# A change to a kernel

A Trainium2 kernel in raw Bass. Each change is traced through the code before it is run; then its result is given, and at the end why.

## The inputs

From the reference program:

~~~python
kernel_name = 'mk_xattn_ffn_d1_seqx_r4_e438a9'
~~~

The reference program's inputs, by name, type and shape:

~~~text
x: float32 [8, 512, 256]
ctx_1024: float32 [8, 512, 256]
L0_xattn_Wq: float32 [256, 256]
L0_xattn_bq: float32 [256]
L0_xattn_Wk: float32 [256, 256]
L0_xattn_bk: float32 [256]
L0_xattn_Wv: float32 [256, 256]
L0_xattn_bv: float32 [256]
L0_xattn_gamma: float32 [256]
L0_xattn_beta: float32 [256]
L0_ffn_gate_w: float32 [8, 256]
L0_ffn_expert_w: float32 [8, 256, 256]
~~~

## The kernel

This version passes the check below. Parts that the changes do not touch are left out, as marked.

~~~python
from contextlib import ExitStack
import concourse.bass as bass
from concourse import mybir
P = 128
F32 = mybir.dt.float32
F32R = mybir.dt.float32r
BF16 = mybir.dt.bfloat16
ALU = mybir.AluOpType
ACT = mybir.ActivationFunctionType
AX_X = mybir.AxisListType.X
H = 16
EPS = 1e-5
Q_BLOCKS = (1, 0, 1, 0, 0, 2)
K_BLOCKS = (0, 1, 1, 0, 2, 0)
Q_STORED = (1, 0, 2)
K_STORED = (2, 0, 1, 0)
Q_PAIRS = (0, 0, 1)
K_PAIRS = (1, 2, 0)
NBLK = len(Q_BLOCKS)
def xattn_ffn_kernel(nc: bass.Bass, x, ctxT, WqT, bq, WkT, bk, WvT, bv, gamma, beta, gateT, expertT, identity_in, out):
    B, S, D = x.shape
    DH = D // H
    TT = S // P
    KC = D // P
    E = gateT.shape[1]
    HG = 4
    NG = H // HG
    GALL = B * NG
    HH = H // KC
    ROWS = NBLK * DH
    SROWS = ROWS + 3
    NT = B * TT
    LOADS = 16
    with ExitStack() as ctx:
        def sb(name, shape, dt=F32):
            return ctx.enter_context(nc.sbuf_tensor(name, shape, dt))
        def sem(name):
            return ctx.enter_context(nc.semaphore(name))
        identity = sb("identity", [P, P])
        w_offset = nc.sbuf_base + (-nc.sbuf_base) % 32
        weights = sb("weights", [P, 3, KC, D])
        wk, wv, wq = [weights[:, i] for i in range(3)]
        bias_q = sb("bias_q", [P, KC])
        bias_k = sb("bias_k", [P, KC])
        bias_v = sb("bias_v", [P, D])
        gamma_bc = sb("gamma_bc", [P, D])
        beta_bc = sb("beta_bc", [P, D])
        tiny = sb("tiny", [P, 1])
        zeros = sb("zeros", [P, 32])
        eps = sb("eps", [P, 1])
        rank_weight = sb("rank_weight", [P, E])
        normed = sb("normed", [P, NT, D])
        NE = E * D + E
        v_offset = nc.sbuf_base + (-nc.sbuf_base) % 32
        v_flat = sb("v_all", [P, 2 * KC * NE])
        v_all = v_flat[:, 0:B * TT * D].rearrange("p (b t d) -> p b t d", b=B, t=TT)
        experts = v_flat[:, 0:KC * NE].rearrange("p (c n) -> p c n", c=KC)
        experts_hi = sb("experts_hi", [P, KC, NE], F32R)
        experts_lo = nc.alloc_sbuf_tensor_at("experts_lo", [P, KC, NE], F32R,
                                             offset=v_offset + 4 * KC * NE)
        xfT_hi = sb("xfT_hi", [P, 2, KC, P], F32R)
        xfT_lo = sb("xfT_lo", [P, 2, KC, P], F32R)
        work_offset = nc.sbuf_base + (-nc.sbuf_base) % 32
        work = sb("work", [P, 16384])
        q_op = sb("q_op", [P, H, S], BF16)
        k_op = sb("k_op", [P, H, S], BF16)
        v_aug = sb("v_aug", [P, 2, TT, HG, 2 * DH])
        zT = sb("zT", [P, 2, S])
        zt = sb("zt", [P, 2, DH, 2 * DH])
        z_sb = sb("z_sb", [P, 2, DH, DH])
        row_max = sb("row_max", [P, 2, 32])
        maxT = sb("maxT", [P, 2, 32])
        shift = sb("shift", [P, 2, 32])
        recip = sb("recip", [P, 2, DH])
        shift_parts = sb("shift_parts", [P, 2, 3, 32], BF16)
        shift_rest = sb("shift_rest", [P, 2, 32])
        bn = sb("bn", [P, 2, TT, 6])
        mv = sb("mv", [P, 2, TT, 2])
        std = sb("std", [P, 2, TT])
        rstd = sb("rstd", [P, 2, TT])
        ps = ctx.enter_context(nc.psum_tensor("ps", [P, 8, 512], F32))
        off = [0]
        def take(n):
            off[0] += n
            return work[:, off[0] - n:off[0]]
        x_in = [take(TT * D).rearrange("p (t d) -> p t d", t=TT) for _ in range(2)]
        ctx_in = [take(KC * S).rearrange("p (c s) -> p c s", c=KC) for _ in range(2)]
        def over_work(name, shape):
            n = shape[0] * shape[1]
            take(n)
            return nc.alloc_sbuf_tensor_at(name, [P] + shape, F32R, offset=work_offset + 4 * (off[0] - n))[:, :, :]
        xnT_hi = over_work("xnT_hi", [KC, S])
        xnT_lo = over_work("xnT_lo", [KC, S])
        wk_hi, wv_hi = [t[:, :, :, :].rearrange("p j c s -> p (j c s)").rearrange("p (c o) -> p c o", c=KC) for t in (xfT_hi, xfT_lo)]
        wq_hi = over_work("wq_hi", [KC, D])
        xn = [take(TT * D).rearrange("p (t d) -> p t d", t=TT),
# ... lines 97 to 101 left out
            "p (i j c s) -> p i j c s", i=2, j=2, c=KC)
        ctx_hi = [ctx_halves[:, 0, j] for j in range(2)]
        ctx_lo = [ctx_halves[:, 1, j] for j in range(2)]
        off[0] = 8192
        parts = [take(2 * 3 * KC * S // 2).bitcast(BF16).rearrange("p (q a m s) -> p q a m s", q=2, a=3, m=KC)
                 for _ in range(2)]
        rest = take(2 * KC * S).rearrange("p (q m s) -> p q m s", q=2, m=KC)
        probs = work[:, :].rearrange("p (g h k q) -> p g h k q", g=2, h=HG, k=TT)
        q_free, k_free = [t[:, 0:2 * HG, :].rearrange("p h s -> p (h s)").bitcast(F32) for t in (q_op, k_op)]
        x_res = [q_free[:, i * D:(i + 1) * D] for i in (0, 1)]
        u = [q_free[:, i * D:(i + 1) * D] for i in (2, 3)]
        x1 = [q_free[:, i * D:(i + 1) * D] for i in (4, 5)]
        xf = [q_free[:, i * D:(i + 1) * D] for i in (6, 7)]
        even = [k_free[:, i * D:(i + 1) * D] for i in (0, 1)]
        odd = [k_free[:, i * D:(i + 1) * D] for i in (2, 3)]
        result = [k_free[:, i * D:(i + 1) * D] for i in (4, 5)]
        smalls = k_free[:, 6 * D:7 * D]
        scaled = [work[:, i * D:(i + 2) * D].rearrange("p (e d) -> p e d", e=2) for i in (0, 2)]
        best = smalls[:, 0:1]
        tied = smalls[:, 8:8 + E]
        first = smalls[:, 16:17]
        chosen = [smalls[:, i:i + E] for i in (24, 32)]
        op_scr = nc.dram_tensor("op_scr", [B, 2, KC, len(K_STORED) * DH, HH * S], BF16, kind="Internal").ap()
        sh_scr = nc.dram_tensor("sh_scr", [2, 3, P, 32], BF16, kind="Internal").ap()
        x_b = x.rearrange("b (t p) d -> b p t d", p=P)
        ctxT_b = ctxT.rearrange("b (c p) s -> b p c s", p=P)
        x_t = x.rearrange("b (t p) d -> (b t) p d", p=P)
        out_t = out.rearrange("b (t p) d -> (b t) p d", p=P)
        wk_in = sem("wk_in")
        wv_in = sem("wv_in")
        wq_in = sem("wq_in")
        identity_loaded = sem("identity_loaded")
        bias_k_in = sem("bias_k_in")
        bias_q_in = sem("bias_q_in")
        bias_v_in = sem("bias_v_in")
        affine_in = sem("affine_in")
        w_high = sem("w_high")
        w_low = sem("w_low")
        consts_set = sem("consts_set")
        ones_set = sem("ones_set")
        x_loaded = [sem(f"x_loaded{j}") for j in range(2)]
        ctx_loaded = [sem(f"ctx_loaded{j}") for j in range(2)]
        ctx_high = sem("ctx_high")
        ctx_low = sem("ctx_low")
        var_done = sem("var_done")
        stats_step = sem("stats_step")
        std_done = sem("std_done")
        rstd_done = sem("rstd_done")
        xn_done = sem("xn_done")
        xn_kept = sem("xn_kept")
        xT_ready = sem("xT_ready")
        xnT_high = sem("xnT_high")
        xnT_low = sem("xnT_low")
        k_ready = sem("k_ready")
# ... lines 156 to 163 left out
        STORES = (len(Q_STORED) * LOADS, len(K_STORED) * LOADS)
        op_loaded = [sem(f"op_loaded{g}") for g in range(NG)]
        OP_LOADS = (len(Q_PAIRS) + len(K_PAIRS)) * LOADS
# ... lines 167 to 184 left out
        y_done = sem("y_done")
        experts_in = sem("experts_in")
        x_res_in = [sem(f"x_res_in{j}") for j in range(2)]
        experts_cut = sem("experts_cut")
        experts_ready = sem("experts_ready")
        e_stats = sem("e_stats")
        e_var = sem("e_var")
        e_std = sem("e_std")
        e_rstd = sem("e_rstd")
        u_done = sem("u_done")
        u_gamma = sem("u_gamma")
        u_beta = sem("u_beta")
        x1_done = sem("x1_done")
        xf_done = sem("xf_done")
        even_set = sem("even_set")
        xfT_ready = sem("xfT_ready")
        xfT_high = sem("xfT_high")
        xfT_low = sem("xfT_low")
        gate_ready = sem("gate_ready")
        best_done = sem("best_done")
        expert_ready = sem("expert_ready")
        mix_done = sem("mix_done")
        scaled_done = sem("scaled_done")
        sum_done = sem("sum_done")
        out_stored = [sem(f"out_stored{j}") for j in range(2)]
        EARLY = 3
        MIX = E - 2
        block = ctx.enter_context(nc.Block())
        def carry_wait_dve():
            nc.vector.memset(tiny[:, 0:1], 0.0)
        known = lambda v: isinstance(v, int)
        ST_BANKS = (0, 1, 7)
        ST_BATCH = NG * HG * TT
        def st_bank(n):
            return ps[:, ST_BANKS[n % 3], :]
        def st_before(n):
            return n - 2 if n >= 3 else max(m for m in range(-ST_BATCH, 0) if (m + ST_BATCH) % 3 == n % 3) + 1
        def mx_bank(G, n):
            if known(G) and G == 0:
                first = 2 if n == 0 or n % 2 else 0
            else:
                first = 4 - 2 * (n % 2)
            return ps[:, first:first + 2, :]
        ZT_BANK = 6
        def for_batches(eng, body):
            body(0)
            with eng.Fori(1, B - 1) as b:
                body(b)
            body(B - 1)
        @block.sync
        def _(sp):
            def load_x(n, j):
                sp.dma_start(x_in[j], x_b[n]).then_inc(x_loaded[j], LOADS)
            def load_ctx(n, j):
                sp.dma_start(ctx_in[j], ctxT_b[n]).then_inc(ctx_loaded[j], LOADS)
            def over_rows(vector):
                return vector.rearrange("(a d) -> a d", a=1).broadcast_to([P, D])
            sp.dma_start(wk, WkT.rearrange("(c p) o -> p c o", p=P)).then_inc(wk_in, LOADS)
            load_ctx(0, 0)
            load_x(0, 0)
            sp.dma_start(identity[:, :], identity_in).then_inc(identity_loaded, LOADS)
            sp.dma_start(bias_k[:, :], bk).then_inc(bias_k_in, LOADS)
            sp.dma_start(wv, WvT.rearrange("(c p) o -> p c o", p=P)).then_inc(wv_in, LOADS)
            sp.dma_start(bias_v[:, :], over_rows(bv)).then_inc(bias_v_in, LOADS)
            sp.dma_start(wq, WqT.rearrange("(c p) o -> p c o", p=P)).then_inc(wq_in, LOADS)
            sp.dma_start(bias_q[:, :], bq).then_inc(bias_q_in, LOADS)
            load_ctx(1, 1)
            load_x(1, 1)
            sp.dma_start(gamma_bc[:, :], over_rows(gamma)).then_inc(affine_in, LOADS)
            sp.dma_start(beta_bc[:, :], over_rows(beta)).then_inc(affine_in, LOADS)
            def store_parts(n, j, side):
                sp.wait_ge(lo_done[side], n + 1)
                sp.wait_ge(mid_done[side], n + 1)
                for i, part in reversed(list(enumerate((Q_STORED, K_STORED)[side]))):
                    sp.dma_start(op_scr[n, side, :, DH * i:DH * (i + 1), :].rearrange("m r (h s) -> (r h) m s", s=S),
                                 parts[j][:, side, part, :, :]).then_inc(op_stored[side][j], LOADS)
            def phase1(p):
                for j in range(2):
                    n = 2 * p + j
                    if not (known(n) and n + 2 >= B):
                        sp.wait_ge(ctx_high, n + 1)
                        sp.wait_ge(ctx_low, n + 1)
                        load_ctx(n + 2, j)
                        sp.wait_ge(xn_done, n + 1)
                        load_x(n + 2, j)
                    if not (known(n) and n == 0):
# ... lines 271 to 274 left out
            def load_op(b, g):
                m, h0 = g * HG // HH, g * HG % HH
                for side, dst, pairs in ((0, q_op, Q_PAIRS), (1, k_op, K_PAIRS)):
                    for i, start in enumerate(pairs):
                        sp.dma_start(dst[2 * DH * i:2 * DH * (i + 1), HG * g:HG * (g + 1), :],
                                     op_scr[b, side, m, DH * start:DH * (start + 2), h0 * S:(h0 + HG) * S].rearrange(
                                         "r (h s) -> r h s", s=S)).then_inc(op_loaded[g], LOADS)
# ... lines 282 to 290 left out
                                     sh_scr[g % 2, part:part + 1].rearrange("x (a c) r -> x c a r", a=4)[:, 0:HG * TT, :, :]
                                     ).then_inc(sh_loaded[g % 2], LOADS)
            phase1(0)
            with sp.Fori(1, B // 2 - 1) as p:
                phase1(p)
            for side in range(2):
                sp.wait_ge(op_stored[side][0], STORES[side])
            load_op(0, 0)
            phase1(B // 2 - 1)
            load_shift(0, 0, True)
            store_parts(B - 1, 1, 0)
            for j in range(2):
                for side in range(2):
                    sp.wait_ge(op_stored[side][j], STORES[side] * (B // 2))
            def phase2(b):
                if known(b) and b == B - 1:
                    sp.wait_ge(v_aug_done, NG * (B - 1))
                    sp.dma_start(experts[:, :, 0:E * D], expertT.rearrange("(c p) n -> p c n", p=P)).then_inc(experts_in, LOADS)
                    sp.dma_start(experts[:, :, E * D:NE], gateT.rearrange("(c p) e -> p c e", p=P)).then_inc(experts_in, LOADS)
                for g in range(NG):
                    G = NG * b + g
                    if not (known(G) and G + 3 >= GALL):
                        if not (known(G) and G == 0):
                            sp.wait_ge(st_ready, HG * TT * G)
                        load_op(b + (g + 3) // NG, (g + 3) % NG)
                    if not (known(G) and G + 1 >= GALL):
                        load_shift(G + 1, (g + 1) % NG, True)
            for_batches(sp, phase2)
            sp.wait_ge(st_ready, HG * TT * (GALL - 2))
            for j in range(2):
                sp.dma_start(x_res[j], x_t[j]).then_inc(x_res_in[j], LOADS)
            for j in range(2):
                sp.wait_ge(x1_done, j + 1)
                sp.dma_start(x_res[j], x_t[2 + j]).then_inc(x_res_in[j], LOADS)
            def phase3(pair, last):
                for j in range(2):
                    T = 2 * pair + j
                    if not last:
                        sp.wait_ge(x1_done, T + 3)
                        sp.dma_start(x_res[j], x_t[T + 4]).then_inc(x_res_in[j], LOADS)
                    sp.wait_ge(sum_done, 3 * (T + 1))
                    sp.dma_start(out_t[T], result[j]).then_inc(out_stored[j], LOADS)
# ... lines 333 to 339 left out
        def _(pool):
            nc.gpsimd.memset(eps[:, :], EPS).then_inc(consts_set, 1)
            nc.gpsimd.memset(zeros[:, :], 0.0).then_inc(consts_set, 1)
            nc.gpsimd.memset(row_max[:, :, :], 0.0).then_inc(consts_set, 1)
# ... lines 344 to 347 left out
            def low_ctx(n, j, p):
                pool.wait_ge(ctx_loaded[j], LOADS * (p + 1))
                pool.wait_ge(ctx_high, n + 1)
                if not (known(n) and n < 2):
                    pool.wait_ge(v_ready, n - 1)
                nc.gpsimd.tensor_tensor(ctx_lo[j], ctx_in[j], ctx_hi[j].bitcast(F32), ALU.subtract).then_inc(ctx_low, 1)
            def low_shift(G, i):
                pool.wait_ge(sh_hi, G + 1)
                pool.wait_ge(shift_set, G + 1)
                nc.gpsimd.tensor_tensor(shift_rest[:, i, :], shift[:, i, :], shift_parts[:, i, 0, :],
                                        ALU.subtract).then_inc(sh_rest, 1)
                pool.wait_ge(sh_rest, G + 1)
                nc.gpsimd.tensor_tensor(shift_parts[:, i, 1, :], shift_rest[:, i, :], zeros[:, :], ALU.add).then_inc(sh_mid, 1)
                pool.wait_ge(sh_mid, G + 1)
                nc.gpsimd.tensor_tensor(shift_parts[:, i, 2, :], shift_rest[:, i, :], shift_parts[:, i, 1, :],
                                        ALU.subtract).then_inc(sh_lo, 1)
            def low_part(n, j, side):
                pool.wait_ge(mid_done[side], n + 1)
                pool.wait_ge(rest_done[side], KC * (n + 1))
                nc.gpsimd.tensor_tensor(parts[j][:, side, 2, :, :], rest[:, side, :, :], parts[j][:, side, 1, :, :],
                                        ALU.subtract).then_inc(lo_done[side], 1)
# ... lines 369 to 372 left out
            def phase1(p):
                for j in range(2):
                    n = 2 * p + j
                    if not (known(n) and n + 1 >= B):
                        low_ctx(n + 1, 1 - j, p + j)
                    if not (known(n) and n == 0):
                        low_part(n - 1, 1 - j, 0)
                    low_part(n, j, 1)
# ... lines 381 to 388 left out
            def add_z(G, tile, i):
                pool.wait_ge(recip_done, G + 1)
                nc.gpsimd.tensor_tensor(z_sb[:, i, :, :], zt[:, i, :, 0:DH],
                                        recip[:, i, :].rearrange("p (c a) -> p c a", a=1).broadcast_to([P, DH, DH]),
                                        ALU.mult).then_inc(z_done, 1)
                pool.wait_ge(z_done, G + 1)
                y = normed[:, tile, :].rearrange("p (c d) -> p c d", d=DH)
                nc.gpsimd.tensor_tensor(y, y, z_sb[:, i, :, :], ALU.add).then_inc(y_done, 1)
            def phase2(b):
                for g in range(NG):
                    G = NG * b + g
                    if not (known(G) and G < 2):
                        pool.wait_ge(pv_done, G - 1)
                    nc.gpsimd.tensor_copy(v_aug[:, g % 2, :, :, 0:DH],
                                          v_all[:, b, :, HG * DH * g:HG * DH * (g + 1)].rearrange("p t (h d) -> p t h d", d=DH)
                                          ).then_inc(v_aug_done, 1)
                    if not (known(G) and G + 1 >= GALL):
                        low_shift(G + 1, (g + 1) % 2)
                    if not (known(G) and G < 2):
                        add_z(G - 2, G - 2, g % 2)
            for_batches(pool, phase2)
            def start_sum(T, j):
                pool.wait_ge(xf_done, T + 1)
                if not (known(T) and T < 2):
                    pool.wait_ge(sum_done, 3 * (T - 1))
                nc.gpsimd.tensor_tensor(even[j], x1[j], xf[j], ALU.add).then_inc(even_set, 1)
            def make_x1(T, j, p):
                pool.wait_ge(u_done, T + 1)
                nc.gpsimd.tensor_tensor(u[j], u[j], gamma_bc[:, :], ALU.mult).then_inc(u_gamma, 1)
                pool.wait_ge(u_gamma, T + 1)
                nc.gpsimd.tensor_tensor(u[j], u[j], beta_bc[:, :], ALU.add).then_inc(u_beta, 1)
                pool.wait_ge(u_beta, T + 1)
                pool.wait_ge(x_res_in[j], LOADS * (p + 1))
                if not (known(T) and T < 2):
                    pool.wait_ge(xf_done, T - 1)
                nc.gpsimd.tensor_tensor(x1[j], u[j], x_res[j], ALU.add).then_inc(x1_done, 1)
            def finish_sum(T, j, p):
                pool.wait_ge(mix_done, MIX * (T + 1))
                nc.gpsimd.tensor_tensor(even[j], even[j], odd[j], ALU.add).then_inc(sum_done, 1)
                for e in range(2):
                    pool.wait_ge(scaled_done, 2 * T + e + 1)
                    pool.wait_ge(sum_done, 3 * T + e + 1)
                    if e == 1 and not (known(T) and T < 2):
                        pool.wait_ge(out_stored[j], LOADS * p)
                    nc.gpsimd.tensor_tensor((even, result)[e][j], even[j], scaled[j][:, e, :], ALU.add).then_inc(sum_done, 1)
# ... lines 434 to 438 left out
            def phase3(p):
                for j in range(2):
                    T = 2 * p + j
                    if not (known(T) and T + 1 >= NT):
                        start_sum(T + 1, 1 - j)
                    if not (known(T) and T + 3 >= NT):
                        make_x1(T + 3, 1 - j, p + 1 + j)
                    if known(T) and T == 0:
                        add_z(GALL - 1, GALL - 1, 1)
                    finish_sum(T, j, p)
# ... lines 449 to 454 left out
        def _(act):
            act.wait_ge(consts_set, 1)
            def take_std(n, j):
                act.wait_ge(var_done, n + 1)
                nc.scalar.activation(std[:, j, :], mv[:, j, :, 1], ACT.Sqrt, bias=eps[:, 0:1]).then_inc(std_done, 1)
            def high_parts(n, j, p, side, ready, bank, bias):
                act.wait_ge(ready, n + 1)
                if not (known(p) and p == 0):
                    act.wait_ge(op_stored[side][j], STORES[side] * p)
                for m in range(KC):
                    nc.scalar.activation(parts[j][:, side, 0, m, :], ps[:, bank + m, :], ACT.Identity,
                                         bias=bias[:, m:m + 1]).then_inc(hi_done[side], 1)
            def middle_part(n, j, side):
                act.wait_ge(rest_done[side], KC * (n + 1))
                nc.scalar.activation(parts[j][:, side, 1, :, :], rest[:, side, :, :], ACT.Copy).then_inc(mid_done[side], 1)
            def high_shift(G, i):
                act.wait_ge(maxT_ready, G + 1)
                if not (known(G) and G < 2):
                    act.wait_ge(sh_stored, LOADS * (G - 1))
                nc.scalar.activation(shift_parts[:, i, 0, :], maxT[:, i, :], ACT.Copy, scale=-1.0).then_inc(sh_hi, 1)
                nc.scalar.activation(shift[:, i, :], maxT[:, i, :], ACT.Copy, scale=-1.0).then_inc(shift_set, 1)
            def high_ctx(n, j, p):
                act.wait_ge(ctx_loaded[j], LOADS * (p + 1))
                if not (known(n) and n < 2):
                    act.wait_ge(v_ready, n - 1)
                nc.scalar.activation(ctx_hi[j], ctx_in[j], ACT.Copy).then_inc(ctx_high, 1)
            act.wait_ge(wk_in, LOADS)
            nc.scalar.activation(wk_hi, wk, ACT.Copy).then_inc(w_high, 1)
            high_ctx(0, 0, 0)
            take_std(0, 0)
            act.wait_ge(wv_in, LOADS)
            nc.scalar.activation(wv_hi, wv, ACT.Copy).then_inc(w_high, 1)
            act.wait_ge(wq_in, LOADS)
            nc.scalar.activation(wq_hi, wq, ACT.Copy).then_inc(w_high, 1)
            act.wait_ge(bias_k_in, LOADS)
            act.wait_ge(bias_q_in, LOADS)
            def phase1(p):
                for j in range(2):
                    n = 2 * p + j
                    last = known(n) and n == B - 1
                    if not last:
                        high_ctx(n + 1, 1 - j, p + j)
                    high_parts(n, j, p, 1, k_ready, 4, bias_k)
                    act.wait_ge(xT_ready, n + 1)
                    nc.scalar.activation(xnT_hi, ps[:, 0:KC, :], ACT.Copy).then_inc(xnT_high, 1)
                    if not last:
                        take_std(n + 1, 1 - j)
# ... lines 502 to 504 left out
                    act.wait_ge(xn_done, n + 1)
                    nc.scalar.activation(normed[:, bass.ds(TT * n, TT), :], xn[j], ACT.Copy).then_inc(xn_kept, 1)
                    high_parts(n, j, p, 0, q_ready, 4 if last else 2, bias_q)
            phase1(0)
# ... lines 509 to 513 left out
            def e_take_std(r, n=2):
                act.wait_ge(e_var, r + 1)
                if not (known(r) and r == 0):
                    act.wait_ge(e_rstd, r)
                nc.scalar.activation(std[:, 0, 0:n], mv[:, 0, 0:n, 1], ACT.Sqrt, bias=eps[:, 0:1]).then_inc(e_std, 1)
            def take_zT(G, i):
                act.wait_ge(pv_done, G + 1)
                if not (known(G) and G < 2):
                    act.wait_ge(zt_done, G - 1)
                elif G == 0:
                    act.wait_ge(xn_kept, B)
                nc.scalar.activation(zT[:, i, :], ps[:, ZT_BANK, :], ACT.Copy).then_inc(zT_done, 1)
            def phase2(b):
                for g in range(NG):
                    G = NG * b + g
                    for h in range(HG):
                        for kt in range(TT):
                            n = HG * TT * G + TT * h + kt
                            act.wait_ge(st_ready, n + 1)
                            if h == 0 and kt == 0 and known(G) and G == 1:
                                for side in range(2):
                                    for j in range(2):
                                        act.wait_ge(op_stored[side][j], STORES[side] * (B // 2))
                            if h == 0 and kt == 0 and not (known(G) and G < 2):
                                act.wait_ge(pv_done, G - 1)
                            nc.scalar.activation(probs[:, g % 2, h, kt, :], st_bank(TT * (HG * g + h) + kt), ACT.Exp).then_inc(exp_done, 1)
                            if h == 1 and kt == 0 and not (known(G) and G + 1 >= GALL):
                                high_shift(G + 1, (g + 1) % 2)
                    if not (known(G) and G < 1):
                        take_zT(G - 1, (g + 1) % 2)
                    if known(G) and G == GALL - 3:
                        e_take_std(0, EARLY)
            for_batches(act, phase2)
            def take_xfT(T, j):
                act.wait_ge(xfT_ready, T + 1)
                if not (known(T) and T < 2):
                    act.wait_ge(expert_ready, (E // 2) * (T - 1))
                nc.scalar.activation(xfT_hi[:, j, :, :], ps[:, 4, 0:D].rearrange("p (c s) -> p c s", c=KC), ACT.Copy).then_inc(xfT_high, 1)
            def scale_last(T, j):
                act.wait_ge(best_done, 4 * (T + 1))
                if not (known(T) and T < 2):
                    act.wait_ge(sum_done, 3 * (T - 1))
                act.wait_ge(expert_ready, (E // 2) * (T + 1))
                for e in range(2):
                    nc.scalar.activation(scaled[j][:, e, :], ps[:, E // 2 - 1, e * D:(e + 1) * D], ACT.Copy,
                                         scale=chosen[j][:, MIX + e:MIX + e + 1]).then_inc(scaled_done, 1)
            e_take_std(1)
            take_xfT(0, 0)
            take_zT(GALL - 1, 1)
            def phase3(p):
                for j in range(2):
                    T = 2 * p + j
                    if not (known(T) and T + 1 >= NT):
                        e_take_std(T + 2)
                        take_xfT(T + 1, 1 - j)
                    scale_last(T, j)
            phase3(0)
            with act.Fori(1, NT // 2 - 1) as p:
                phase3(p)
            phase3(NT // 2 - 1)
        @block.vector
        def _(dve):
            def batch_stats(n, j, p):
                dve.wait_ge(x_loaded[j], LOADS * (p + 1))
                for t in range(TT):
                    nc.vector.bn_stats(bn[:, j, t, :], x_in[j][:, t, :]).then_inc(stats_step, 1)
                dve.wait_ge(stats_step, TT * (n + 1))
                carry_wait_dve()
                for t in range(TT):
                    ins = nc.vector.bn_aggr(mv[:, j, t, :], bn[:, j, t, :])
                ins.then_inc(var_done, 1)
            def norm_batch(n, j):
                dve.wait_ge(std_done, n + 1)
                nc.vector.reciprocal(rstd[:, j, :], std[:, j, :]).then_inc(rstd_done, 1)
                dve.wait_ge(rstd_done, n + 1)
                dve.wait_ge(var_done, n + 1)
                if not (known(n) and n < 2):
                    dve.wait_ge(xT_ready, n - 1)
                    dve.wait_ge(xn_kept, n - 1)
                for t in range(TT):
                    ins = nc.vector.tensor_scalar(xn[j][:, t, :], x_in[j][:, t, :], mv[:, j, t, 0:1], rstd[:, j, t:t + 1],
                                                  ALU.subtract, ALU.mult)
                ins.then_inc(xn_done, 1)
            def take_rest(n, j, side, bank, bias):
                if not (known(n) and n == 0):
                    dve.wait_ge(lo_done[side], n)
                    dve.wait_ge(mid_done[side], n)
                for m in range(KC):
                    dve.wait_ge(hi_done[side], KC * n + m + 1)
                    nc.vector.scalar_tensor_tensor(rest[:, side, m, :], ps[:, bank + m, :], bias[:, m:m + 1],
                                                   parts[j][:, side, 0, m, :], ALU.add, ALU.subtract).then_inc(rest_done[side], 1)
            def row_maxima(G, i, unit):
                dve.wait_ge(scores_ready, 2 * HG * G + unit + 1)
                nc.vector.reduce_max(row_max[:, i, 2 * unit:2 * unit + 2], mx_bank(G, unit), AX_X).then_inc(max_done, 1)
            def transpose_max(G, i):
                dve.wait_ge(max_done, 2 * HG * (G + 1))
                if not (known(G) and G < 2):
                    dve.wait_ge(shift_set, G - 1)
                nc.vector.transpose(maxT[:, i, :], row_max[:, i, :]).then_inc(maxT_ready, 1)
            def low_weight(i, w, w_hi, w_lo):
                dve.wait_ge(w_high, i + 1)
                nc.vector.tensor_tensor(w_lo, w, w_hi.bitcast(F32), ALU.subtract).then_inc(w_low, 1)
# ... lines 616 to 626 left out
            def phase1(p):
                for j in range(2):
                    n = 2 * p + j
                    last = known(n) and n == B - 1
                    def first_max(*units):
                        if last:
                            for unit in units:
                                row_maxima(0, 0, unit)
# ... lines 635 to 643 left out
                    dve.wait_ge(xnT_high, n + 1)
                    nc.vector.tensor_tensor(xnT_lo, ps[:, 0:KC, :], xnT_hi.bitcast(F32), ALU.subtract).then_inc(xnT_low, 1)
                    first_max(1)
                    if not last:
                        norm_batch(n + 1, 1 - j)
                    dve.wait_ge(v_ready, n + 1)
                    for i in range(2):
                        ins = nc.vector.tensor_tensor(v_all[:, n, 2 * i:2 * i + 2, :],
                                                      ps[:, 6 + i, :].rearrange("p (t d) -> p t d", t=2),
                                                      bias_v[:, :].rearrange("p (a d) -> p a d", a=1).broadcast_to([P, 2, D]), ALU.add)
                    ins.then_inc(v_done, 1)
                    first_max(2, 3, 4)
                    if last:
# ... lines 657 to 663 left out
            def token_major(G, i):
                dve.wait_ge(zT_done, G + 1)
                if not (known(G) and G < 2):
                    dve.wait_ge(z_done, G - 1)
                nc.vector.transpose(zt[:, i, :, :], zT[:, i, :].rearrange("p (a c) -> p c a", c=DH)).then_inc(zt_done, 1)
                dve.wait_ge(zt_done, G + 1)
                nc.vector.reciprocal(recip[:, i, :], zt[:, i, :, DH]).then_inc(recip_done, 1)
# ... lines 671 to 673 left out
            def gather_stats(slots, count):
                dve.wait_ge(e_stats, count)
                carry_wait_dve()
                for i in slots:
                    ins = nc.vector.bn_aggr(mv[:, 0, i, :], bn[:, 0, i, :])
                ins.then_inc(e_var, 1)
            def invert_std(r, n):
                dve.wait_ge(e_std, r + 1)
                nc.vector.reciprocal(rstd[:, 0, 0:n], std[:, 0, 0:n]).then_inc(e_rstd, 1)
            def apply_norm(i, T, j, slot):
                if i == 0:
                    if not (known(T) and T < 2):
                        dve.wait_ge(x1_done, T - 1)
                elif not (known(T) and T < 2):
                    dve.wait_ge(even_set, T - 1)
                    dve.wait_ge(xfT_ready, T - 1)
                nc.vector.tensor_scalar((u, xf)[i][j], source[i](T, j), mv[:, 0, slot, 0:1], rstd[:, 0, slot:slot + 1],
                                        ALU.subtract, ALU.mult).then_inc((u_done, xf_done)[i], 1)
# ... lines 692 to 703 left out
                    apply_norm(i, *t, i)
            def phase2(b):
                for g in range(NG):
                    G = NG * b + g
                    for unit in range(2 * HG):
                        if not (known(G) and G + 2 >= GALL):
                            row_maxima(G + 2, g % 2, unit)
                        if unit == 0 and not (known(G) and G + 1 >= GALL):
                            transpose_max(G + 1, (g + 1) % 2)
                        if unit == 2 and not (known(G) and G < 2):
                            token_major(G - 2, g % 2)
                    if known(G) and G == GALL - 4:
                        dve.wait_ge(y_done, EARLY)
                        for T in range(EARLY):
                            nc.vector.bn_stats(bn[:, 0, T, :], normed[:, T, :]).then_inc(e_stats, 1)
                        gather_stats(range(EARLY), EARLY)
                    if known(G) and G == GALL - 2:
                        dve.wait_ge(experts_in, 2 * LOADS)
                        nc.vector.tensor_copy(experts_hi[:, :, :], experts).then_inc(experts_cut, 1)
                        invert_std(0, EARLY)
                        dve.wait_ge(e_rstd, 1)
                        dve.wait_ge(st_ready, HG * TT * (GALL - 2))
                        apply_norm(0, 0, 0, 0)
                        apply_norm(0, 1, 1, 1)
            for_batches(dve, phase2)
            dve.wait_ge(experts_cut, 1)
            dve.wait_ge(v_aug_done, GALL)
            nc.vector.tensor_tensor(experts_lo[:, :, :], experts, experts_hi[:, :, :].bitcast(F32), ALU.subtract).then_inc(experts_ready, 1)
            def choose(T, j, step):
                score = ps[:, 5, D - E:D]
                if step == 0:
                    dve.wait_ge(gate_ready, T + 1)
                    nc.vector.reduce_max(best, score, AX_X).then_inc(best_done, 1)
                elif step == 1:
                    dve.wait_ge(best_done, 4 * T + 1)
                    nc.vector.scalar_tensor_tensor(tied, score, best, rank_weight[:, :], ALU.is_equal, ALU.mult).then_inc(best_done, 1)
                elif step == 2:
                    dve.wait_ge(best_done, 4 * T + 2)
                    nc.vector.reduce_max(first, tied, AX_X).then_inc(best_done, 1)
                else:
                    if not (known(T) and T < 2):
                        dve.wait_ge(scaled_done, 2 * (T - 1))
                    dve.wait_ge(best_done, 4 * T + 3)
                    nc.vector.tensor_scalar(chosen[j], rank_weight[:, :], first, None, ALU.is_equal).then_inc(best_done, 1)
            def mix(T, j, e):
                if e == 0:
                    dve.wait_ge(best_done, 4 * T + 4)
                    dve.wait_ge(even_set, T + 1)
                if e % 2 == 0:
                    dve.wait_ge(expert_ready, (E // 2) * T + e // 2 + 1)
                if e >= 2:
                    dve.wait_ge(mix_done, MIX * T + e - 1)
                out_e = ps[:, e // 2, (e % 2) * D:(e % 2 + 1) * D]
                if e == 1:
                    if not (known(T) and T < 2):
                        dve.wait_ge(sum_done, 3 * (T - 1))
                    nc.vector.tensor_scalar(odd[j], out_e, chosen[j][:, e:e + 1], None, ALU.mult).then_inc(mix_done, 1)
                else:
                    total = (even, odd)[e % 2][j]
                    nc.vector.scalar_tensor_tensor(total, out_e, chosen[j][:, e:e + 1], total, ALU.mult, ALU.add).then_inc(mix_done, 1)
            def low_xfT(T, j):
                dve.wait_ge(xfT_high, T + 1)
                if not (known(T) and T < 2):
                    dve.wait_ge(expert_ready, (E // 2) * (T - 1))
                nc.vector.tensor_tensor(xfT_lo[:, j, :, :], ps[:, 4, 0:D].rearrange("p (c s) -> p c s", c=KC),
                                        xfT_hi[:, j, :, :].bitcast(F32), ALU.subtract).then_inc(xfT_low, 1)
            apply_norm(0, 2, 0, 2)
            dve.wait_ge(x1_done, 1)
            nc.vector.bn_stats(bn[:, 0, 1, :], x1[0]).then_inc(e_stats, 1)
            gather_stats([1], EARLY + 1)
            token_major(GALL - 2, 0)
            invert_std(1, 2)
            dve.wait_ge(e_rstd, 2)
            dve.wait_ge(e_var, 2)
            apply_norm(1, 0, 0, 1)
            low_xfT(0, 0)
            dve.wait_ge(y_done, GALL - 4)
            def phase3(p):
                for j in range(2):
                    T = 2 * p + j
                    def early():
                        choose(T, j, 0)
                        choose(T, j, 1)
                    def middle():
                        choose(T, j, 2)
                        choose(T, j, 3)
                    def late():
                        mix(T, j, 0)
                        mix(T, j, 1)
# ... lines 793 to 812 left out
            phase3(NT // 2 - 1)
        @block.tensor
        def _(pe):
            def thirds(dst, pairs):
                for n, (l, r) in enumerate(pairs):
                    ins = nc.tensor.matmul(dst, l, r, start=(n == 0), stop=(n == len(pairs) - 1))
                return ins
            batch_of = {}
            def G_batch(G):
                return G // NG if known(G) else batch_of["b"]
            def G_pair(G):
                return G // 2 + 1 if known(G) else 2 * batch_of["b"] + batch_of["g"] // 2 + 1
            def score_unit(G, g, h, half):
                for qt in (2 * half, 2 * half + 1):
                    score(G, g, h, qt)
            def score(G, g, h, qt):
                unit = 2 * h + qt // 2
                if qt % 2 == 0:
# ... lines 831 to 842 left out
                hd = HG * g + h
                ins = nc.tensor.matmul(mx_bank(G, unit)[:, qt % 2, :], q_op[0:ROWS, hd, qt * P:(qt + 1) * P], k_op[0:ROWS, hd, :],
                                       start=True, stop=True)
                if qt % 2:
                    ins.then_inc(scores_ready, 1)
            def phase1(p):
                for j in range(2):
# ... lines 850 to 852 left out
                    def first_max(*units):
                        if last:
                            for unit in units:
                                score_unit(0, 0, unit // 2, unit % 2)
# ... lines 857 to 863 left out
                    for m in range(KC):
                        cols = slice(m * P, (m + 1) * P)
                        ins = thirds(ps[:, 4 + m, :], [(w[:, c, cols], t[:, c, :]) for c in range(KC) for w, t in (
                            (wk_hi, ctx_hi[j]), (wk_lo, ctx_hi[j]), (wk_hi, ctx_lo[j]))])
                    ins.then_inc(k_ready, 1)
                    first_max(0)
                    if first:
# ... lines 871 to 874 left out
                    for t in range(TT):
                        for c in range(KC):
                            ins = nc.tensor.transpose(ps[:, c, t * P:(t + 1) * P], xn[j][:, t, c * P:(c + 1) * P], identity[:, :])
                    ins.then_inc(xT_ready, 1)
                    if first:
                        pe.wait_ge(w_low, 2)
# ... lines 881 to 883 left out
                    for t in range(TT):
                        rows = slice(t * P, (t + 1) * P)
                        ins = thirds(ps[:, 6 + t // 2, (t % 2) * D:(t % 2 + 1) * D], [(x[:, c, rows], w[:, c, :]) for c in range(KC) for x, w in (
                            (ctx_hi[j], wv_hi), (ctx_lo[j], wv_hi), (ctx_hi[j], wv_lo))])
                    ins.then_inc(v_ready, 1)
                    first_max(1, 2, 3)
                    if first:
# ... lines 891 to 898 left out
                    for m in range(KC):
                        cols = slice(m * P, (m + 1) * P)
                        ins = thirds(ps[:, (4 if last else 2) + m, :], [(w[:, c, cols], t[:, c, :]) for c in range(KC) for w, t in (
                            (wq_hi, xnT_hi), (wq_lo, xnT_hi), (wq_hi, xnT_lo))])
                    ins.then_inc(q_ready, 1)
                    first_max(*range(4, 2 * HG))
            phase1(0)
# ... lines 906 to 912 left out
            def shifted(G, g, h, kt):
                n = TT * (HG * g + h) + kt
                if h == 0 and kt == 0:
                    pe.wait_ge(sh_loaded[g % 2], 3 * LOADS * G_pair(G))
                if not (known(G) and TT * HG * G + TT * h + kt < 3):
                    pe.wait_ge(exp_done, ST_BATCH * G_batch(G) + st_before(n))
                hd = HG * g + h
                nc.tensor.matmul(st_bank(n), k_op[0:SROWS, hd, kt * P:(kt + 1) * P], q_op[0:SROWS, hd, :],
                                 start=True, stop=True).then_inc(st_ready, 1)
            def attend(G, i, kt):
                if kt == 0:
                    pe.wait_ge(v_aug_done, G + 1)
                    if not (known(G) and G == 0):
                        pe.wait_ge(zT_done, G)
                pe.wait_ge(exp_done, HG * TT * G + (HG - 1) * TT + kt + 1)
                for h in range(HG):
                    ins = nc.tensor.matmul(ps[2 * DH * h:2 * DH * (h + 1), ZT_BANK, :], v_aug[:, i, kt, h, :],
                                           probs[:, i, h, kt, :], start=(kt == 0), stop=(kt == TT - 1),
                                           tile_position=(0, 2 * DH * h))
                if kt == TT - 1:
                    ins.then_inc(pv_done, 1)
            for h in range(HG):
                for half in range(2):
                    score_unit(1, 1, h, half)
            def phase2(b):
                for g in range(NG):
                    G = NG * b + g
                    def mx(h, half, second):
                        if not (known(G) and G + 2 >= GALL):
                            batch_of["b"] = b + (g + 2) // NG
                            score(G + 2, (g + 2) % NG, h, 2 * half + second)
                    def st(h, kt):
                        batch_of["b"], batch_of["g"] = b, g
                        shifted(G, g, h, kt)
                    for h in range(HG):
                        st(h, 0)
                        mx(h, 0, 0)
                        st(h, 1)
                        mx(h, 0, 1)
                        st(h, 2)
                        if not (known(G) and G == 0):
                            attend(G - 1, (g + 1) % 2, h)
                        mx(h, 1, 0)
                        st(h, 3)
                        mx(h, 1, 1)
            for_batches(pe, phase2)
            def transpose_xf(T, j):
                pe.wait_ge(xf_done, T + 1)
                if not (known(T) and T == 0):
                    pe.wait_ge(xfT_low, T)
                for c in range(KC):
                    ins = nc.tensor.transpose(ps[:, 4, c * P:(c + 1) * P], xf[j][:, c * P:(c + 1) * P], identity[:, :])
                ins.then_inc(xfT_ready, 1)
            def halves(T, j, dst, cols):
                passes = [(l, r, c) for c in range(KC) for l, r in ((xfT_hi, experts_hi), (xfT_lo, experts_hi), (xfT_hi, experts_lo))]
                for n, (l, r, c) in enumerate(passes):
                    ins = nc.tensor.matmul(dst, l[:, j, c, :], r[:, c, cols], start=(n == 0), stop=(n == len(passes) - 1))
                return ins
            def gates(T, j):
                pe.wait_ge(xfT_high, T + 1)
                pe.wait_ge(xfT_low, T + 1)
                if not (known(T) and T == 0):
                    pe.wait_ge(best_done, 4 * T)
                halves(T, j, ps[:, 5, 0:D], slice(NE - D, NE)).then_inc(gate_ready, 1)
            def expert_pair(T, j, i):
                if not (known(T) and T == 0):
                    if i < MIX // 2:
                        pe.wait_ge(mix_done, MIX * (T - 1) + 2 * i + 2)
                    else:
                        pe.wait_ge(scaled_done, 2 * T)
                halves(T, j, ps[:, i, :], slice(2 * D * i, 2 * D * (i + 1))).then_inc(expert_ready, 1)
            for kt in range(TT):
                if kt == TT - 1:
                    pe.wait_ge(max_done, 2 * HG * GALL)
                    transpose_xf(0, 0)
                attend(GALL - 1, 1, kt)
            pe.wait_ge(exp_done, HG * TT * GALL)
            pe.wait_ge(experts_ready, 1)
            pe.wait_ge(experts_cut, 1)
            gates(0, 0)
            def phase3(p):
                for j in range(2):
                    T = 2 * p + j
                    more = not (known(T) and T + 1 >= NT)
                    for i in range(E // 2):
                        expert_pair(T, j, i)
                        if i == 1 and more:
                            transpose_xf(T + 1, 1 - j)
                    if more:
                        gates(T + 1, 1 - j)
            phase3(0)
            with pe.Fori(1, NT // 2 - 1) as p:
                phase3(p)
            phase3(NT // 2 - 1)
def kernel(x, ctx_1024, L0_xattn_Wq, L0_xattn_bq, L0_xattn_Wk, L0_xattn_bk, L0_xattn_Wv, L0_xattn_bv,
# ... lines 1008 to 1011 left out
    D = x.shape[-1]
# ... lines 1013 to 1016 left out
    arrays = {
# ... lines 1018 to 1026 left out
        "beta": c(L0_xattn_beta),
        "gateT": c(np.asarray(L0_ffn_gate_w).T),
        "expertT": c(np.transpose(np.asarray(L0_ffn_expert_w), (2, 0, 1)).reshape(D, -1)),
        "identity_in": np.eye(P, dtype=np.float32),
    }
    nc = bacc.Bacc("TRN2", target_bir_lowering=False, num_devices=1)
    args = [nc.dram_tensor(f"in_{k}", a.shape, mybir.dt.from_np(a.dtype), kind="ExternalInput").ap() for k, a in arrays.items()]
    out = nc.dram_tensor("out_0", x.shape, F32, kind="ExternalOutput").ap()
# ... lines 1035 to 1038 left out
~~~

## The check

Each version is built for the chip and then run in the instruction-level simulator with its race detector on. The run must end, and the outputs must be finite and agree with the reference within bounds. A version can fail by a data race, a semaphore race, a deadlock, NaN or inf, wrong values, a read of memory that it has not written, or a refusal by the build. The simulator fills memory that was never written with NaN and refuses most reads of bytes that still belong to an earlier tile.

## Change 1, to the kernel above

~~~diff
--- before.py
+++ after.py
@@ -50,11 +50,12 @@
         eps = sb("eps", [P, 1])
         rank_weight = sb("rank_weight", [P, E])
         normed = sb("normed", [P, NT, D])
-        NE = E * D + E
+        NE = E * D
         v_offset = nc.sbuf_base + (-nc.sbuf_base) % 32
         v_flat = sb("v_all", [P, 2 * KC * NE])
         v_all = v_flat[:, 0:B * TT * D].rearrange("p (b t d) -> p b t d", b=B, t=TT)
         experts = v_flat[:, 0:KC * NE].rearrange("p (c n) -> p c n", c=KC)
+        gate = sb("gate", [P, KC, E])
         experts_hi = sb("experts_hi", [P, KC, NE], F32R)
         experts_lo = nc.alloc_sbuf_tensor_at("experts_lo", [P, KC, NE], F32R,
                                              offset=v_offset + 4 * KC * NE)
@@ -116,6 +117,7 @@
         odd = [k_free[:, i * D:(i + 1) * D] for i in (2, 3)]
         result = [k_free[:, i * D:(i + 1) * D] for i in (4, 5)]
         smalls = k_free[:, 6 * D:7 * D]
+        xfT = [work[:, (4 + i * KC) * D:(4 + i * KC) * D + KC * P].rearrange("p (c s) -> p c s", c=KC) for i in range(2)]
         scaled = [work[:, i * D:(i + 2) * D].rearrange("p (e d) -> p e d", e=2) for i in (0, 2)]
         best = smalls[:, 0:1]
         tied = smalls[:, 8:8 + E]
@@ -135,6 +137,7 @@
         bias_q_in = sem("bias_q_in")
         bias_v_in = sem("bias_v_in")
         affine_in = sem("affine_in")
+        gate_in = sem("gate_in")
         w_high = sem("w_high")
         w_low = sem("w_low")
         consts_set = sem("consts_set")
@@ -199,6 +202,7 @@
         even_set = sem("even_set")
         xfT_ready = sem("xfT_ready")
         xfT_high = sem("xfT_high")
+        xfT_whole = sem("xfT_whole")
         xfT_low = sem("xfT_low")
         gate_ready = sem("gate_ready")
         best_done = sem("best_done")
@@ -250,6 +254,7 @@
             sp.dma_start(bias_q[:, :], bq).then_inc(bias_q_in, LOADS)
             load_ctx(1, 1)
             load_x(1, 1)
+            sp.dma_start(gate[:, :, :], gateT.rearrange("(c p) e -> p c e", p=P)).then_inc(gate_in, LOADS)
             sp.dma_start(gamma_bc[:, :], over_rows(gamma)).then_inc(affine_in, LOADS)
             sp.dma_start(beta_bc[:, :], over_rows(beta)).then_inc(affine_in, LOADS)
             def store_parts(n, j, side):
@@ -305,8 +310,7 @@
             def phase2(b):
                 if known(b) and b == B - 1:
                     sp.wait_ge(v_aug_done, NG * (B - 1))
-                    sp.dma_start(experts[:, :, 0:E * D], expertT.rearrange("(c p) n -> p c n", p=P)).then_inc(experts_in, LOADS)
-                    sp.dma_start(experts[:, :, E * D:NE], gateT.rearrange("(c p) e -> p c e", p=P)).then_inc(experts_in, LOADS)
+                    sp.dma_start(experts, expertT.rearrange("(c p) n -> p c n", p=P)).then_inc(experts_in, LOADS)
                 for g in range(NG):
                     G = NG * b + g
                     if not (known(G) and G + 3 >= GALL):
@@ -478,6 +482,7 @@
                 if not (known(n) and n < 2):
                     act.wait_ge(v_ready, n - 1)
                 nc.scalar.activation(ctx_hi[j], ctx_in[j], ACT.Copy).then_inc(ctx_high, 1)
+            nc.scalar.activation(std[:, 0, 0:1], eps[:, 0:1], ACT.Copy).then_inc(std_done, 1)
             act.wait_ge(wk_in, LOADS)
             nc.scalar.activation(wk_hi, wk, ACT.Copy).then_inc(w_high, 1)
             high_ctx(0, 0, 0)
@@ -548,7 +553,9 @@
                 act.wait_ge(xfT_ready, T + 1)
                 if not (known(T) and T < 2):
                     act.wait_ge(expert_ready, (E // 2) * (T - 1))
-                nc.scalar.activation(xfT_hi[:, j, :, :], ps[:, 4, 0:D].rearrange("p (c s) -> p c s", c=KC), ACT.Copy).then_inc(xfT_high, 1)
+                nc.scalar.activation(xfT[j], ps[:, 4, 0:D].rearrange("p (c s) -> p c s", c=KC), ACT.Copy).then_inc(xfT_whole, 1)
+                act.wait_ge(xfT_whole, T + 1)
+                nc.scalar.activation(xfT_hi[:, j, :, :], xfT[j], ACT.Copy).then_inc(xfT_high, 1)
             def scale_last(T, j):
                 act.wait_ge(best_done, 4 * (T + 1))
                 if not (known(T) and T < 2):
@@ -583,7 +590,7 @@
                     ins = nc.vector.bn_aggr(mv[:, j, t, :], bn[:, j, t, :])
                 ins.then_inc(var_done, 1)
             def norm_batch(n, j):
-                dve.wait_ge(std_done, n + 1)
+                dve.wait_ge(std_done, n + 2)
                 nc.vector.reciprocal(rstd[:, j, :], std[:, j, :]).then_inc(rstd_done, 1)
                 dve.wait_ge(rstd_done, n + 1)
                 dve.wait_ge(var_done, n + 1)
@@ -718,7 +725,7 @@
                             nc.vector.bn_stats(bn[:, 0, T, :], normed[:, T, :]).then_inc(e_stats, 1)
                         gather_stats(range(EARLY), EARLY)
                     if known(G) and G == GALL - 2:
-                        dve.wait_ge(experts_in, 2 * LOADS)
+                        dve.wait_ge(experts_in, LOADS)
                         nc.vector.tensor_copy(experts_hi[:, :, :], experts).then_inc(experts_cut, 1)
                         invert_std(0, EARLY)
                         dve.wait_ge(e_rstd, 1)
@@ -730,7 +737,7 @@
             dve.wait_ge(v_aug_done, GALL)
             nc.vector.tensor_tensor(experts_lo[:, :, :], experts, experts_hi[:, :, :].bitcast(F32), ALU.subtract).then_inc(experts_ready, 1)
             def choose(T, j, step):
-                score = ps[:, 5, D - E:D]
+                score = ps[:, 5, 0:E]
                 if step == 0:
                     dve.wait_ge(gate_ready, T + 1)
                     nc.vector.reduce_max(best, score, AX_X).then_inc(best_done, 1)
@@ -765,7 +772,7 @@
                 dve.wait_ge(xfT_high, T + 1)
                 if not (known(T) and T < 2):
                     dve.wait_ge(expert_ready, (E // 2) * (T - 1))
-                nc.vector.tensor_tensor(xfT_lo[:, j, :, :], ps[:, 4, 0:D].rearrange("p (c s) -> p c s", c=KC),
+                nc.vector.tensor_tensor(xfT_lo[:, j, :, :], xfT[j],
                                         xfT_hi[:, j, :, :].bitcast(F32), ALU.subtract).then_inc(xfT_low, 1)
             apply_norm(0, 2, 0, 2)
             dve.wait_ge(x1_done, 1)
@@ -959,7 +966,7 @@
             def transpose_xf(T, j):
                 pe.wait_ge(xf_done, T + 1)
                 if not (known(T) and T == 0):
-                    pe.wait_ge(xfT_low, T)
+                    pe.wait_ge(xfT_whole, T)
                 for c in range(KC):
                     ins = nc.tensor.transpose(ps[:, 4, c * P:(c + 1) * P], xf[j][:, c * P:(c + 1) * P], identity[:, :])
                 ins.then_inc(xfT_ready, 1)
@@ -969,12 +976,16 @@
                     ins = nc.tensor.matmul(dst, l[:, j, c, :], r[:, c, cols], start=(n == 0), stop=(n == len(passes) - 1))
                 return ins
             def gates(T, j):
-                pe.wait_ge(xfT_high, T + 1)
-                pe.wait_ge(xfT_low, T + 1)
+                pe.wait_ge(xfT_whole, T + 1)
                 if not (known(T) and T == 0):
                     pe.wait_ge(best_done, 4 * T)
-                halves(T, j, ps[:, 5, 0:D], slice(NE - D, NE)).then_inc(gate_ready, 1)
+                for c in range(KC):
+                    ins = nc.tensor.matmul(ps[:, 5, 0:E], xfT[j][:, c, :], gate[:, c, :], start=(c == 0), stop=(c == KC - 1))
+                ins.then_inc(gate_ready, 1)
             def expert_pair(T, j, i):
+                if i == 0:
+                    pe.wait_ge(xfT_high, T + 1)
+                    pe.wait_ge(xfT_low, T + 1)
                 if not (known(T) and T == 0):
                     if i < MIX // 2:
                         pe.wait_ge(mix_done, MIX * (T - 1) + 2 * i + 2)
@@ -987,6 +998,7 @@
                     transpose_xf(0, 0)
                 attend(GALL - 1, 1, kt)
             pe.wait_ge(exp_done, HG * TT * GALL)
+            pe.wait_ge(gate_in, LOADS)
             pe.wait_ge(experts_ready, 1)
             pe.wait_ge(experts_cut, 1)
             gates(0, 0)
~~~

### Trace

1. The diff, in order.
 - `NE` drops from E*D+E to E*D; this resizes `v_flat`, `experts`, `experts_hi`, `experts_lo`. New SBUF tensor `gate` [P, KC, E].
 - New `xfT[0..1]` views in `work`.
 - New semaphores `gate_in`, `xfT_whole`.
 - SP loads `gate` early; the two expert loads become one.
 - ACT gains an early Copy of `eps` into `std[:, 0, 0:1]` that increments `std_done`.
 - `take_xfT` copies bank 4 to `xfT[j]`, then `xfT[j]` to `xfT_hi`.
 - `norm_batch` waits `std_done` n+2; the `experts_in` wait is now LOADS.
 - `score` is `ps[:, 5, 0:E]`; `low_xfT` reads `xfT[j]`.
 - `transpose_xf` waits `xfT_whole`; `gates` waits `xfT_whole` and is an fp32 matmul; `expert_pair` i=0 waits `xfT_high` and `xfT_low`; PE waits `gate_in`.

2. Shapes. Output rows `2*DH*h` for four heads fill 128 partitions, so DH=16, D=256, KC=2. `zt` against `zT` gives S=512, TT=4. The spacing in `smalls` and expert banks 0 to 3 below bank 4 give E=8, MIX=6. NE goes from 2056 to 2048.

3. Does everything still fit in `v_flat`? It now has 4*2048=8192 floats. `v_all` needs B*1024, so B=8 fits exactly. The old size 8224 allowed no larger even B either (10 would need 10240). `experts` is floats 0:4096; `experts_lo` starts at byte 16384 and ends at 32768, the end of the tensor. `expert_pair` with i=3 takes columns 1536:2048, inside NE. These bounds hold.

4. Space. Per partition `v_flat` shrinks 128 bytes, `experts_hi` 64, and `gate` adds 64. The printed tensors before the change sum as 9912 (through `rank_weight`) + 32768 + 32896 + 16448 + 4096 + 65536 + 32768 + 12288 + 2048 + 1536 + 320 = 210616 bytes at B=8, against about 212,800. Afterwards 210488, plus alignment. There is room. The source of `ctx_halves` is in left-out lines; by its factors it needs 4096 elements, which even the reduced `experts_hi` has, so nothing printed overruns.

5. Expert load. SP waits `v_aug_done >= NG*(B-1)`, so batches 0 to B-2 have been copied out. The load covers floats 0:4096, batches 0 to 3. At B=8 the last batch sits at 7168:8192, under `experts_lo`, whose write waits `v_aug_done >= GALL`. One DMA adds 16 in total, and DVE waits LOADS=16, the full completion value the Trainium skill's DMA page requires. No later DMA shares the semaphore.

6. `gate`. Its own tensor, written only by the SP load, with `gate_in` reaching 16. PE waits `gate_in >= LOADS` before `gates(0, 0)`, and later gates follow in PE order. It is read under the same name.

7. The early ACT Copy. `act.wait_ge(consts_set, 1)` stands directly before, and Pool's first increment belongs to `eps`; the old Sqrt bias relied on this same order. `std` slot 0 has no earlier reader. Could DVE take the 1 as a real result? `take_std(0)` brings `std_done` to 2, `take_std(n)` to n+2; `norm_batch(0)` waits 2, a middle n=3 waits 5, n=B-1 waits B+1. All match, and every printed increment is on ACT. Could the early write land after the Sqrt of `take_std(0, 0)`? Both are ACT writes, with the full `wk_hi` and `ctx_hi` copies between them; the Trainium skill's TensorE page calls ACT strict FIFO. No ACT instruction reads the dummy value, so there is no read-after-write needing a semaphore. Closed, with slight doubt about how a detector treats a same-engine overwrite.

8. Where does `xfT` lie? `xfT[0]` is work[1024:1280], `xfT[1]` is work[1536:1792]. `scaled` takes 0:512 and 512:1024, so there is no overlap. `probs` group 0, h=0 holds kt=2 at 1024:1536 and kt=3 at 1536:2048. The last even group, GALL-2, is read by `attend(GALL-2, 0, kt)`. Can ACT write `xfT[0]` before that ends? In phase2 with G=GALL-1, `take_zT(GALL-2, 0)` executes `act.wait_ge(pv_done, GALL-1)`, raised by the last matmul of that attend, and ACT reaches `take_xfT(0, 0)` only later. `attend(GALL-1, 1)` reads floats from 8192 up. Both first writes are safe.

9. Reuse of `xfT[j]`. For T>=2 ACT waits `expert_ready >= 4*(T-1)`. T=2: value 4, all experts of T=0 complete. `gates(0)` was issued before them on PE, and the TensorE page states matmuls complete in program order. `expert_pair(0, 0, 0)` waited `xfT_low >= 1`, so DVE's read of `xfT[0]` had completed, and `xfT_high >= 1`, so ACT's own read had too. T=9: 32, experts of T=7 done. T=NT-1 follows the same pattern. This is closed.

10. First readers. ACT waits `xfT_whole >= T+1` before its second Copy, so its same-engine read is covered. DVE waits `xfT_high >= T+1`, which is later still. PE `gates(T)` waits `xfT_whole >= T+1`. The matmuls now reading `xfT_hi` and `xfT_lo` are only the experts, which wait both at i=0; i=1..3 follow on the same queue.

11. Bank 4. `transpose_xf(T)` waits `xfT_whole >= T`; ACT's first Copy is now the only reader, since DVE reads SBUF. So the weaker wait covers every access, and the bank has no ACT/DVE pair left.

12. Bank 5. `gates(0)` follows `max_done >= 2*HG*GALL`, which covers the earlier maxima reads. `gates(T)` waits `best_done >= 4*T`, past both `score` reads of T-1. Output columns 0:8 match `score`; start on c=0 and stop on c=1 make one group, with nothing else open in the bank.

13. Is the gate matmul legal and right? lhsT `xfT[j][:, c, :]` is [128 features, 128 tokens], rhs [128 features, 8]; the result is tokens by experts. Both are F32, as in `attend`. The sum runs over c=0,1 with `gateT` split `(c p)` the same way. Full fp32 is not coarser than the three split products. `xfT_hi` still comes from an ACT write with F32R output, and hi+lo still rebuilds the same value. DVE's two SBUF inputs both start at partition 0, so the quadrant hazard is absent.

14. Deadlock? PE at T=0: `gates(0)` needs `xfT_whole` 1 from ACT, which needs `xfT_ready` 1, issued inside the final attend. `expert_pair(0,0,0)` needs `xfT_low` 1, from `low_xfT(0, 0)` before DVE's phase3. At T=1, `transpose_xf(1)` comes at i=1 of T=0, ACT's `take_xfT(1)` precedes `scale_last(0)`, and `gates(1)` waits only for ACT. The `xfT_low` wait moved later on PE than in the old `gates`, so no cycle is added there. DVE's phase3 order is left out, but its printed waits on PE are unchanged.

15. Weighing. No count, bound or ordering fault was found. The riskiest new access is the `xfT` overlay on `probs`, closed by `act.wait_ge(pv_done, G + 1)` in `take_zT` for first use and by `expert_ready` for reuse. Small residues are the same-engine overwrite of `std` and the hidden lines. The forecast is that the version passes.

Verdict before the run: it passes the check (chance of passing: 88 in 100).

### Result

The version passed the check.

## Why change 1 passed

A near version failed with a data race:

~~~text
PsumBankConflict: PSUM bank conflict (core 0): DVE READ(ps) and the earlier Activation READ(ps) both use PSUM bank 4, partitions 0-31, and nothing orders them: the earlier instruction is Activation instruction #695 and engine DVE is only synchronized with Activation instructions through #694.
Prior Instruction I-1959 : ACT Activation out=[dt.float32@work_set+1024:[[16384, 128], [1, 256]]] in=[dt.float32@ps_set+2048:[[4096, 128], [1, 256]], 0, 1, 0] func=ActivationFunctionType.Copy  update:S[xfT_whole]++1
[cut]
~~~

From that version to this one:

~~~diff
--- before.py
+++ after.py
@@ -554,6 +554,7 @@
                 if not (known(T) and T < 2):
                     act.wait_ge(expert_ready, (E // 2) * (T - 1))
-                nc.scalar.activation(xfT_hi[:, j, :, :], ps[:, 4, 0:D].rearrange("p (c s) -> p c s", c=KC), ACT.Copy).then_inc(xfT_high, 1)
                 nc.scalar.activation(xfT[j], ps[:, 4, 0:D].rearrange("p (c s) -> p c s", c=KC), ACT.Copy).then_inc(xfT_whole, 1)
+                act.wait_ge(xfT_whole, T + 1)
+                nc.scalar.activation(xfT_hi[:, j, :, :], xfT[j], ACT.Copy).then_inc(xfT_high, 1)
             def scale_last(T, j):
                 act.wait_ge(best_done, 4 * (T + 1))
@@ -772,5 +773,5 @@
                 if not (known(T) and T < 2):
                     dve.wait_ge(expert_ready, (E // 2) * (T - 1))
-                nc.vector.tensor_tensor(xfT_lo[:, j, :, :], ps[:, 4, 0:D].rearrange("p (c s) -> p c s", c=KC),
+                nc.vector.tensor_tensor(xfT_lo[:, j, :, :], xfT[j],
                                         xfT_hi[:, j, :, :].bitcast(F32), ALU.subtract).then_inc(xfT_low, 1)
             apply_norm(0, 2, 0, 2)
@@ -966,5 +967,4 @@
                 pe.wait_ge(xf_done, T + 1)
                 if not (known(T) and T == 0):
-                    pe.wait_ge(xfT_low, T)
                     pe.wait_ge(xfT_whole, T)
                 for c in range(KC):
~~~

The easiest place to break was PSUM bank 4, which holds the transposed tile. In the near version ACT read it twice: first for `xfT_hi`, raising `xfT_high`, then for `xfT[j]`, raising `xfT_whole`. DVE's `low_xfT` waited only `xfT_high` and read the same bank, so nothing ordered it against the second ACT read. The message names that pair: the earlier instruction is ACT's Copy to `work_set+1024` with `update:S[xfT_whole]`, #695, while DVE is synchronized only through #694.

Two reads are enough. The message states the conflict, and the Trainium skill's PSUM page says a ScalarE read against a VectorE read on one bank and quadrant collides.

In the passing version only the first Copy reads `ps[:, 4, 0:D]`. After `act.wait_ge(xfT_whole, T + 1)` the second Copy reads `xfT[j]` in SBUF, and so does `low_xfT`. DVE's wait on `xfT_high` therefore also covers the write of `xfT[j]`.

That also makes `pe.wait_ge(xfT_whole, T)` enough before the next transpose overwrites bank 4, because its one reader has finished. The near version waited for `xfT_low` there as well. The `xfT` overlay on `probs` is first written after `take_zT(GALL-2)` has passed `act.wait_ge(pv_done, G + 1)`, and is reused after `expert_ready`.

The trace in hindsight. The forecast was right. Steps 10 and 11 decided it: one ACT reader of the transposed tile, and a chain through `xfT_whole` and `xfT_high`.

Step 14 is false in "`gates(1)` waits only for ACT". `gates` also has `pe.wait_ge(best_done, 4 * T)`, so `gates(1)` needs `best_done` at 4, raised by DVE's `choose`. That wait stood in the kernel before, and `choose` for T=0 needs only `gate_ready` 1 from another engine: its `best_done` waits are on DVE's own increments, and, being T<2, it has no `scaled_done` wait. The calls of DVE's phase3 are partly left out, so that step leaned on unseen order; the run ended without deadlock.

The result does not settle step 7's doubt about a same-engine overwrite: the Sqrt of `take_std(0, 0)` first waits `var_done`, which DVE raises only after it has waited for ACT Copies issued after the one into `std[:, 0, 0:1]`, so this overwrite is not an unwaited one. The result settles nothing about the chip either.

To carry over. When a PSUM tile gains a second copy-out, check every reader on another engine against the last read of that bank, not just against the semaphore of the data it needs. Reads against reads count too.
